# A change to a kernel

A Trainium2 kernel in Tile. Each change is traced through the code before it is run; then its result is given, and at the end why.

## The inputs

From the reference program:

~~~python
kernel_name = 'mk_conv_seq_d2_conv_nchw128_68a323'
~~~

The reference program's inputs, by name, type and shape:

~~~text
x: float32 [4, 128, 128, 128]
L0_conv_ln1_g: float32 [128]
L0_conv_ln1_b: float32 [128]
L0_conv_w_qkv: float32 [128, 384]
L0_conv_w_out: float32 [128, 128]
L0_conv_b_out: float32 [128]
L0_conv_ln2_g: float32 [128]
L0_conv_ln2_b: float32 [128]
L0_conv_w_p0: float32 [128, 256]
L0_conv_b_p0: float32 [256]
L0_conv_dw_k: float32 [256, 1, 5, 5]
L0_conv_bn_g: float32 [256]
L0_conv_bn_b: float32 [256]
L0_conv_w_p2: float32 [256, 128]
L0_conv_b_p2: float32 [128]
L1_conv_w1: float32 [128, 128, 3, 3]
L1_conv_w2: float32 [128, 128, 3, 3]
L1_conv_gamma1: float32 [128]
L1_conv_beta1: float32 [128]
L1_conv_gamma2: float32 [128]
L1_conv_beta2: float32 [128]
~~~

## The kernel

This version passes the check below. Parts that the changes do not touch are left out, as marked.

~~~python
from contextlib import ExitStack, nullcontext
import concourse.bass as bass
import concourse.tile as tile
from concourse import bass_isa, mybir
from concourse.masks import make_identity
from concourse._compat import with_exitstack
F32 = mybir.dt.float32
F8 = mybir.dt.float8e4
AF = mybir.ActivationFunctionType
ALU = mybir.AluOpType
AX = mybir.AxisListType
P = 128
HEADS = 4
HD = P // HEADS
RS = 16
STEP = RS - 2
NR = (P - RS) // STEP + 1
NT = RS * RS
RB = 4
LB = 8
NBLK = P // RB
NU2 = NBLK // 2
QW = P + 2
LN_EPS = 1e-5
BN_EPS = 1e-5
ROUND = 12582912.0
N_TAPS = 25
MAX_SCORE = 64.0
GR = 16
CW = P // 2
KD = 2 * (GR + 4)
NCK = 8
NG = P // GR + 1
UW = 4 * NG * CW - CW
MANUAL = {mybir.EngineType.PE, mybir.EngineType.Activation, mybir.EngineType.DVE, mybir.EngineType.SP}
def row_chunks(start, stop, n=RB):
    return [(r, min(n, stop - r)) for r in range(start, stop, n)]
# ... lines 38 to 65 left out
):
    nc = tc.nc
    B = x.shape[0]
    PSUM = bass.MemoryType.PSUM
    tag = "s" if safe else "f"
    const = ctx.enter_context(tc.tile_pool(name=f"const_{tag}", bufs=1))
    dram = ctx.enter_context(
        tc.tile_pool(name=f"dram_{tag}", bufs=1, space=bass.MemoryType.DRAM)
    )
    xf_d = [dram.tile([P, P * P], F32, name=f"xf_d{b}") for b in range(B)]
    y2_d = [dram.tile([4 * GR, P, NG, CW], F32, name=f"y2_d{b}") for b in range(B - 1)]
    y2_d.append(dram.tile([4 * GR, NG, P, CW], F32, name=f"y2_d{B - 1}"))
    cv_d = [dram.tile([P // GR, 2 * P, GR * P], F32, name=f"cv_d{b}") for b in range(B - 1)]
    cv_d.append(dram.tile([2 * P, GR * P * P // GR], F32, name=f"cv_d{B - 1}"))
    dw_d = [
        dram.tile([NCK, 2, 2 * n, 3 * 8 * 32], F32, name=f"dw_d{m}") for m, n in enumerate((2 * GR, KD - 2 * GR))
    ]
    pad_d = dram.tile([2 * GR + 3, 7, 2 * P], F32, name="pad_d")
    band_d = dram.tile([32, 3, KD, 2 * P], F32, name="band_d")
    c1_d = [dram.tile([P, P * P], F32, name=f"c1_d{b}") for b in range(B - 1)]
    id_d = [dram.tile([P, P * P], F32, name=f"id_d{b}") for b in range(B)]
    vectors, used = const.tile([P, 25], F32, name="vectors"), [0]
    def vector(v, name):
        n = v.shape[0] // P
        t = vectors[:, used[0] : used[0] + n]
        used[0] += n
        nc.sync.dma_start(out=t, in_=v.rearrange("(h p) -> p h", p=P))
        return t
    nc.scalar.preload_act_table_set("natural_log_exp_and_others")
    ident = const.tile([P, P], F32, name="ident")
    make_identity(nc, ident)
    ones = const.tile([P, HD], F32, name="ones")
# ... lines 98 to 101 left out
    wqkv = const.tile([P, 3 * P], F32, name="wqkv")
    nc.sync.dma_start(out=wqkv, in_=w_qkv)
    g1, b1 = vector(ln1_g, "g1"), vector(ln1_b, "b1")
    wo = const.tile([P, P], F32, name="wo")
# ... lines 106 to 108 left out
    wp0 = const.tile([P, 2, P], F32, name="wp0")
    nc.sync.dma_start(out=wp0, in_=w_p0.rearrange("p (h m) -> p h m", h=2))
    bp0 = vector(b_p0, "bp0")
    with (
        tc.tile_pool(name=f"prep_{tag}", bufs=1) as prep,
        tc.tile_pool(name=f"ps_p_{tag}", bufs=1, space=PSUM) as ps_p,
    ):
        center = prep.tile([P, P], F32, name="center")
        nc.vector.tensor_scalar(center, ident, -1.0 / P, None, ALU.add)
        nc.vector.tensor_scalar(wqkv[:, :P], wqkv[:, :P], float(HD) ** -0.5, None, ALU.mult)
        pb = ps_p.tile([P, 8], F32, name="pb")
        nc.tensor.matmul(pb[:, 0:1], wqkv[:, :P], b1, start=True, stop=True)
        nc.vector.tensor_copy(qb, pb[:, 0:1])
        bv = prep.tile([P, 1], F32, name="bv")
# ... lines 123 to 131 left out
        for w in (wqkv, wp0.rearrange("p h m -> p (h m)")):
            n = w.shape[1]
            pw = ps_p.tile([P, 3 * P], F32, name="pw")
# ... lines 135 to 140 left out
    stp = sctx.enter_context(tc.tile_pool(name=f"st0_{tag}", bufs=1))
    st0 = stp.tile([P, NCK, 2, 4, len(units), 6], F32, name="st0")
    mvp = stp.tile([P, 2, NCK * 2 * 4], F32, name="mvp")
    def chunk_stats(k):
        flat = st0[:, k].rearrange("p a j n s -> p (a j) (n s)")
        for m in range(8):
            nc.vector.bn_aggr(mvp[:, :, m // 4 * 4 * NCK + 4 * k + m % 4], flat[:, m, :])
    U = 2 * RB * P
    pixel_units = [(b, k) for b in range(B) for k in range(NU2)]
    lctx, ld, loaded = ctx.enter_context(ExitStack()), [], {}
    def pixels(k):
        return slice(k * U, (k + 1) * U)
    def load(n):
        b, k = pixel_units[n]
        cv = ld[0].tile([P, 2, U], F32, name="cv")
        src, px = (cv_d[b][k // 2], pixels(k % 2)) if b < B - 1 else (cv_d[b], pixels(k))
        nc.sync.dma_start(out=cv, in_=src.rearrange("(h p) n -> p h n", p=P)[:, :, px])
        loaded[n] = [cv]
    def load_xf(n):
        b, k = pixel_units[n]
        xf = ld[0].tile([P, U], F32, name="xfl")
        if b < B - 1:
            nc.sync.dma_start(out=xf, in_=xf_d[b][:, pixels(k)])
        else:
            nc.sync.dma_start(
                out=xf.rearrange("p (g c) -> p g c", c=P),
                in_=xf_d[b].rearrange("p (g r c) -> p g r c", r=GR, c=P)[:, :, k, :],
            )
        loaded[n].append(xf)
    def first_loads():
        for n in range(2):
            load(n)
            load_xf(n)
    with ExitStack() as actx:
        pool = lambda name, bufs, **k: actx.enter_context(
            tc.tile_pool(name=f"{name}_{tag}", bufs=bufs, **k)
# ... lines 177 to 185 left out
        pool = lambda name, bufs: bctx.enter_context(tc.tile_pool(name=f"{name}_{tag}", bufs=bufs))
        xp, yp, sums = pool("xp", 2), pool("yp", 2), pool("sums", 1)
        att, attn_t, attn_v = pool("att", 2 if safe else 4), pool("attn_t", 2), pool("attn_v", 2)
        y2t = [[y2p.tile([P, RB, 2, CW], F32, name=f"y2_{h}{n}") for n in range(2)] for h in range(2)]
        ut_ = [up.tile([P, UW], F32, name=f"u{n}") for n in range(3)]
        wt_ = [up.tile([P, 3, 8, 32], F32, name=f"w{n}") for n in range(3)]
        for w in wt_:
            nc.gpsimd.memset(w, 0.0)
        def turned(ring):
            ring.append(ring.pop(0))
            return ring[-1]
        stores = []
        xb, xr, yr, qs, kr, ob = {}, {}, {}, {}, {}, {}
        def scratch(n):
            return turned(ut_)[:, :n]
        def rows_in(b, g, m, n):
            d = y2_d[b][m : m + n, g] if b == B - 1 else y2_d[b][m : m + n, :, g]
            return d.rearrange("m p x -> p m x")
        def band_matrices():
            held = {}
            def zeros():
                zero = scratch(28 * CW)
                nc.gpsimd.memset(zero, 0.0)
                held["rows"] = rows = scratch(2 * N_TAPS).rearrange("p (h t) -> p h t", h=2)
                nc.sync.dma_start(out=rows, in_=dw_k.rearrange("(h p) o i j -> p h (o i j)", p=P))
                n = (2 * GR + 3) * 7 * 2 * P // P
                nc.sync.dma_start(
                    out=pad_d.rearrange("y x c -> (y x c)").rearrange("(p n) -> p n", p=P),
                    in_=zero[:, :n],
                )
                held["zero"] = zero
            def edge(b, m, n, g):
                nc.gpsimd.dma_start(
                    out=rows_in(b, g, m, n), in_=held["zero"][:, : n * CW].rearrange("p (n x) -> p n x", x=CW)
                )
            def turned_taps():
                held["taps"] = taps = scratch(2 * P)[:N_TAPS]
                pm = ps_m.tile([P, 2, P], F32, name="pm")[:N_TAPS]
                for h in range(2):
                    nc.tensor.transpose(pm[:, h], held["rows"][:, h], ident)
                nc.vector.tensor_copy(taps, pm.rearrange("p h c -> p (h c)"))
            def padded_taps():
                for dy in range(5):
                    nc.sync.dma_start(
                        out=pad_d[GR - 1 + dy, 1:6, :], in_=held["taps"][5 * dy : 5 * dy + 5, :]
                    )
            def by_outputs(ro):
                for eo in range(2):
                    nc.sync.dma_start(
                        out=band_d[2 * ro + eo].rearrange("s (r e) c -> r s (e c)", e=2),
                        in_=bass.AP(
                            pad_d.tensor,
                            pad_d[GR - 1 - ro, 1 - eo, 0:1].offset,
                            [[7 * 2 * P, GR + 4], [4 * P, 3], [1, 4 * P]],
                        ),
                    )
            def load(c, s):
                by_m = scratch(32 * 64)[:KD].rearrange("p (m c) -> p m c", m=32)
                nc.sync.dma_start(
                    out=by_m, in_=band_d[:, s, :, c : c + 64].rearrange("m p c -> p m c")
                )
                held[c, s] = by_m
# ... lines 248 to 269 left out
            def several(*steps):
                def run_all():
                    for s in steps:
                        s()
                return run_all
# ... lines 275 to 282 left out
            for ro in range(GR):
                steps.append(several(*each(edge, edges[ro : ro + 1]), lambda ro=ro: by_outputs(ro)))
            steps += [lambda: None, lambda: load(*pieces[0])]
            def clear():
                for t in ut_:
                    nc.gpsimd.memset(t, 0.0)
            for n, p in enumerate(pieces):
                steps.append(
                    several(lambda p=p: turn(*p, 0), *each(load, pieces[n + 1 : n + 2]))
                )
                steps.append(lambda p=p: turn(*p, 1))
            steps.append(clear)
            return steps
        def quantised(n, w):
            q = const.tile([P, 9, P], F8, name=f"wq{n}")
            ks = const.tile([P, 1], F32, name=f"kscale{n}")
            wq.append(q)
            kscale.append(ks)
            held = {}
            def load():
                held["w"] = scratch(9 * P)
                nc.sync.dma_start(out=held["w"], in_=w)
            def largest():
                am = small.tile([P, 1], F32, name="am", bufs=2)
                nc.vector.tensor_reduce(am, held["w"], AX.X, ALU.max, apply_absolute_value=True)
                held["row"] = row = rowp.tile([4, 256], F32, name="row")
                store(row[0:1, :P].rearrange("a p -> p a"), am)
            def spread():
                row = held["row"]
                held["am"] = dev.tile([P, 256], F32, name="rstd")[:, :P]
                nc.sync.dma_start(out=held["am"], in_=bass.AP(row.tensor, row.offset, [[0, P], [1, P]]))
            def scales():
                alpha = held["alpha"] = small.tile([P, 1], F32, name="alpha", bufs=2)
                nc.vector.tensor_reduce(alpha, held["am"], AX.X, ALU.max)
                nc.vector.tensor_scalar(alpha, alpha, 1e-12, None, ALU.add)
                nc.vector.tensor_scalar(ks, alpha, 1.0 / 105.0, None, ALU.mult)
                held["ra"] = small.tile([P, 1], F32, name="ra", bufs=2)
                nc.vector.reciprocal(held["ra"], alpha)
            def clip():
                nc.vector.tensor_scalar(held["w"], held["w"], held["ra"], 1.0, ALU.mult, ALU.min)
            def widen():
                nc.vector.tensor_scalar(held["w"], held["w"], -1.0, 7.0, ALU.max, ALU.mult)
            def to_int():
                nc.vector.tensor_scalar(held["w"], held["w"], ROUND, None, ALU.add)
            def to_f8():
                nc.vector.tensor_scalar(
                    q.rearrange("p t o -> p (t o)"), held["w"], ROUND, None, ALU.subtract, saturate=False
                )
            def clip_all():
                scales()
                clip()
            return [load, largest, spread, clip_all, widen, to_int, to_f8]
        def selector(room):
            sel = room[:, : 4 * P].rearrange("p (q m) -> p q m", m=P)
            firsts = ident[:, 0:P:32]
            nc.vector.tensor_copy(
                sel, bass.AP(firsts.tensor, firsts.offset, [firsts.ap[0], firsts.ap[1], [0, P]])
            )
            return sel
        def normalise(src, n, sel=None):
            held = {}
            w = n // 4
            def squares():
                held["sq"] = sq = work.tile([P, LB * P], F32, name="sq")
                nc.scalar.activation(sq[:, :n], src(), AF.Square)
            def variance():
                ps = ps_m.tile([P, 2, 256], F32, name="pm")
# ... lines 350 to 355 left out
                held["rstd"] = rstd = dev.tile([P, 256], F32, name="rstd")
# ... lines 357 to 362 left out
            def deviation():
                rstd = held.pop("rstd")[:, :w]
                nc.scalar.activation(rstd, rstd, AF.Ln, bias=eps_t)
                nc.scalar.activation(rstd, rstd, AF.Exp, scale=-0.5)
                if sel is not None:
                    held["rstd"] = rstd
                    return
                held["row"] = row = rowp.tile([4, 256], F32, name="row")
                nc.scalar.dma_start(out=row[:, :w], in_=rstd[0:P:32, :])
            def spread():
                if sel is not None:
                    rstd = held.pop("rstd")
                    held["all"] = [ps_m.tile([P, 2, n // 4], F32, name="pm") for _ in range(2)]
# ... lines 376 to 379 left out
                    held["xn"] = xnp.tile([P, LB * P], F32, name="xn")
                    return
                row = held.pop("row")
                held["xn"] = xn = xnp.tile([P, LB * P], F32, name="xn")
# ... lines 384 to 387 left out
            def scaled():
                xn = held.pop("xn")
                halves = [xn[:, hh * n // 2 : (hh + 1) * n // 2] for hh in range(2)]
                for hh, t in enumerate(halves):
                    by = held["all"][hh].rearrange("p q w -> p (q w)") if sel is not None else t
                    nc.vector.tensor_tensor(t, by, src()[:, hh * n // 2 : (hh + 1) * n // 2], ALU.mult)
                return halves
            return squares, variance, deviation, spread, scaled
        def store(out, in_):
            stores.append((out, in_))
        def flush(n, engine=nc.sync):
            for out, in_ in stores[:n]:
                engine.dma_start(out=out, in_=in_)
            del stores[:n]
        def product(out, w, v):
            for q in range(4):
                m = slice(32 * q, 32 * q + 32)
                nc.tensor.matmul(out[m], w[:, m], v, start=True, stop=True)
        def rows_of(t, r, n):
            return t[:, r : r + n, :].rearrange("p r c -> p (r c)")
        def windows(a, n):
            a = a[:, : n * P]
            return bass.AP(a.tensor, a.offset, [a.ap[0], [STEP, NR], [P, n], [1, RS]])
        def load_rows(pool, name, t, r, n):
            b, i = bands[t]
            xt = pool.tile([P, LB * P], F32, name=name)
            nc.sync.dma_start(
                out=xt[:, : n * P].rearrange("p (r c) -> p r c", c=P),
                in_=x[b, :, i * STEP + r : i * STEP + r + n, :],
            )
            return xt
        def row_blocks(t):
            return row_chunks(0 if bands[t][1] == 0 else 2, RS, LB)
        def load_ahead(t, n):
            if t + 1 < len(bands):
                nxt = row_blocks(t + 1)[n]
                xb[t + 1, nxt[0]] = load_rows(xp, "xt", t + 1, *nxt)
        def ln1_begin(t):
            b, i = bands[t]
            qs[t] = yp.tile([P, RS, P], F32, name="q")
            if i:
                nc.gpsimd.tensor_copy(rows_of(qs[t], 0, 2), rows_of(qs[t - 1], RS - 2, 2))
            for held, name in ((yr, "yr"), (kr, "kr")):
                held[t] = yp.tile([P, NR, RS, RS], F32, name=name)
                if i:
                    nc.gpsimd.tensor_copy(
                        held[t][:, :, 0:2, :], held[t - 1][:, :, RS - 2 :, :]
                    )
        def ln1_chunks(t, sel=None):
            chunks = []
            for at, (r, n) in enumerate(row_blocks(t)):
# ... lines 439 to 442 left out
                def second(r=r, n=n, at=at, held=held, scaled=scaled):
                    held["xn"] = scaled()
                    load_ahead(t, at)
                    for hh in range(2):
                        nc.gpsimd.tensor_copy(
                            yr[t][:, :, r + hh * n // 2 : r + (hh + 1) * n // 2, :],
                            windows(held["xn"][hh], n // 2),
                        )
                def project(m, hh, r=r, n=n // 2, held=held):
                    r = r + hh * n
                    pm = ps_m.tile([P, 512], F32, name="pm")
                    product(pm[:, : n * P], wqkv[:, m * P : (m + 1) * P], held["xn"][hh])
                    if m:
                        nc.scalar.copy(kr[t][:, :, r : r + n, :], windows(pm, n))
                    else:
                        nc.scalar.activation(
                            rows_of(qs[t], r, n), pm[:, : n * P], AF.Identity, bias=qb
                        )
                chunks.append(
                    [squares, variance, deviation, spread, second]
                    + [lambda p=project, m=m, hh=hh: p(m, hh) for hh in range(2) for m in range(2)]
                )
            return chunks
        def post_begin(t):
            b, i = bands[t]
            rows = RS if i == NR - 1 else STEP
            o = ob[t]
            if i:
                nc.gpsimd.tensor_tensor(o[:, 0:2, :], o[:, 0:2, :], ob[t - 1][:, RS - 2 :, :], ALU.add)
                nc.gpsimd.tensor_scalar(o[:, 0:2, :], o[:, 0:2, :], 0.5, 1.0, ALU.mult, ALU.mult)
            seam = o[:, :rows, STEP : STEP * NR].rearrange("p r (j c) -> p r j c", c=STEP)[:, :, :, 0:2]
            nc.gpsimd.tensor_scalar(seam, seam, 0.5, 1.0, ALU.mult, ALU.mult)
        def finished(t):
            return row_chunks(0, RS if bands[t][1] == NR - 1 else STEP, LB)
        def fetch(t, n):
            xr[t, n] = load_rows(rp, "xr", t, *finished(t)[n])
        def post_chunks(t, sel=None):
            b, i = bands[t]
            chunks = []
            for at, (r, n) in enumerate(finished(t)):
# ... lines 483 to 486 left out
                def project(hh, r=r, n=n, at=at, held=held):
                    if hh == 0:
                        held["xf"] = xfp.tile([P, LB * P], F32, name="xf")
                    px = slice(hh * n // 2 * P, (hh + 1) * n // 2 * P)
                    pm = ps_m.tile([P, 512], F32, name="pm")
                    po = pm[:, : n // 2 * P]
                    product(po, wo, rows_of(ob[t], r + hh * n // 2, n // 2))
                    nc.vector.scalar_tensor_tensor(
                        held["xf"][:, px], po, bo, xr[t, at][:, px], ALU.add, ALU.add
                    )
                    if hh:
# ... lines 498 to 501 left out
                def second(held=held, scaled=scaled):
                    held["xn"] = scaled()
                def p0(h, hh, r=r, n=n // 2, held=held):
                    row = i * STEP + r + hh * n
                    pm = ps_m.tile([P, 512], F32, name="pm")
                    product(pm[:, : n * P], wp0[:, h, :], held["xn"][hh])
                    y = y2t[h].pop(0)
                    y2t[h].append(y)
                    nc.scalar.activation(
                        y[:, :n],
# ... lines 512 to 515 left out
                    for a, z in ((0, cut), (cut, n)):
                        if z > a:
# ... lines 518 to 521 left out
                            )
                chunks.append(
                    [lambda p=project: p(0), lambda p=project: p(1), squares, variance, deviation, spread, second]
                    + [lambda p=p0, h=h, hh=hh: p(h, hh) for hh in range(2) for h in range(2)]
                )
            return chunks
        def spread(t):
            halves = [t[64 * half + 1 : 64 * half + 64 : 8] for half in range(2)]
            return t[0:P:2], t[1:P:8], halves
        def weights(wt, k, jj, dma):
            for d, out in zip(dw_d, spread(wt.rearrange("p s c m -> p (s c m)"))):
                dma(out=out, in_=d[k, jj])
        def depthwise(outs, wt, ut, n):
            for j in range(n // 4):
                for s, (a, z) in ((1, (0, CW)), (0, (1, CW)), (2, (0, CW - 1))):
                    for half in range(2):
                        hs = slice(64 * half, 64 * half + 64)
                        for q in range(4):
                            c = 4 * j + q
                            nc.tensor.matmul(
                                outs[half][32 * q : 32 * q + 32, j, :, a:z],
                                wt[hs, s, c, :], ut[hs, :, c, a + s - 1 : z + s - 1],
                                start=(s == 1), stop=(s == 2),
                            )
        def fill(t, b, g0, ng, ch, n, first=True, second=True):
            main, _, halves = spread(t)
            parts = [(0, nc.sync, main)] if first else []
            for a, engine, out in parts + [(h, nc.gpsimd, t) for h, t in enumerate(halves) if second]:
                m, g = out.shape[0], g0 + (out is not main)
                src = y2_d[b][2 * GR * a : 2 * GR * a + m]
                if b == B - 1:
                    engine.dma_start(
                        out=out.rearrange("p g c x -> p g (c x)"),
                        in_=src[:, g : g + ng, ch : ch + n, :].rearrange("m g c x -> m g (c x)"),
                    )
                else:
                    src = src[:, ch : ch + n].rearrange("m c g x -> m (c g x)")
                    engine.dma_start(out=out, in_=src[:, CW * g : CW * g + UW])
        def result_of(b, g0, ng, half, ch, nj):
            if b < B - 1:
                return bass.AP(
                    cv_d[b].tensor, cv_d[b][g0, P * half + ch, 0:1].offset, [[CW, P], [2 * P * GR * P, ng], [1, CW]]
                )
            return bass.AP(
                cv_d[b].tensor, cv_d[b][P * half + ch, g0 * CW : g0 * CW + 1].offset,
                [[NBLK // RB * CW, P], [4 * P * P, nj], [1, ng * CW]],
            )
        def conv_steps(n, ahead=2):
            b, g0, ng = units[n]
            nc_ = min(8, 32 // ng)
            nk = NCK if ng == P // GR else NCK // 2
            tiles = [(k, jj, c) for k in range(nk) for jj in range(2) for c in range(0, 8, nc_)]
            steps, U, W = [], {}, {}
            nj = nc_ // 4
            def load(at):
                k, jj, c = tiles[at]
                if c == 0:
                    W[k, jj] = turned(wt_)
                    weights(W[k, jj], k, jj, nc.sync.dma_start)
                if b < B - 1:
                    t = scratch(UW)
                    U[at] = bass.AP(t.tensor, t.offset, [t.ap[0], [CW, ng], [NG * CW, nc_], [1, CW]])
                    fill(t, b, 0, ng, 16 * k + 8 * jj + c, nc_)
                    return
                ut = scratch(ng * nc_ * CW)
                U[at] = ut = ut.rearrange("p (g c x) -> p g c x", g=ng, c=nc_)
                fill(ut, b, g0, ng, 16 * k + 8 * jj + c, nc_)
            def products(at):
                k, jj, c0 = tiles[at]
                ut, wt = U.pop(at), W[k, jj]
                pc = [ps_m.tile([P, nj, ng, CW], F32, name="pm") for _ in range(2)]
                depthwise(pc, wt[:, :, c0:], ut, nc_)
                for half in range(2):
                    cv = cp.tile([P, nj, ng, CW], F32, name="c")
# ... lines 596 to 604 left out
            def begin():
                for at in range(ahead):
                    load(at)
            steps.append(begin)
            for at in range(len(tiles)):
                def one(at=at):
                    if at + ahead < len(tiles):
                        load(at + ahead)
                    products(at)
                steps.append(one)
            return steps
        def score_banks(at, ng):
            sc = ps_s.tile([P, 2, 2, NT], F32, name=f"sc{at % 2}")
            return [
                sc[:, half].rearrange("p a n -> p (a n)").rearrange("p (j g x) -> p j g x", g=ng, x=CW)
                for half in range(2)
            ]
        def conv_rest(n, pool, next_loads):
            b = B - 1
            whole = [[(NCK // 2 + i // 2, i % 2, c, P // GR) for c in (0, 4)] for i in range(NCK)]
            parts = [[(i // 2, i % 2, 0, P // GR // 2)] for i in range(NCK)]
            groups = whole[:1]
            for i in range(NCK):
                groups += whole[i + 1 : i + 2] + parts[i : i + 1]
            tiles = [item for group in groups for item in group]
            ahead = 6
            U, W = {}, {}
            def load(at, g, m, main=True, halo=True):
                k, jj, c, ng = tiles[at]
                fill(U[at][:, g : g + m], b, P // GR - ng + g, m, 16 * k + 8 * jj + c, 32 // ng, main, halo)
            def begin(at):
                k, jj, c, ng = tiles[at]
                U[at] = turned(us)[:, : 32 * CW].rearrange("p (g c x) -> p g c x", g=ng, c=32 // ng)
                if c == 0:
                    W[k, jj] = turned(ws)
                    weights(W[k, jj], k, jj, nc.gpsimd.dma_start)
            us, ws = list(ut_), list(wt_)
            for n_ in range(ahead - len(us)):
                us.append(pool.tile([P, 32 * CW], F32, name=f"ur{n_}"))
                ws.append(pool.tile([P, 3, 8, 32], F32, name=f"wr{n_}"))
                for t in (us[-1], ws[-1]):
                    nc.gpsimd.memset(t, 0.0)
            for at in range(ahead):
                begin(at)
                load(at, 0, tiles[at][3] - 1, halo=False)
                load(at, 0, tiles[at][3] - 2, main=False)
            def step(at):
                k, jj, c, ng = tiles[at]
                nj = 8 // ng
                pc = score_banks(at, ng)
                depthwise(pc, W[k, jj][:, :, c:], U[at], 4 * nj)
                for half in range(2):
                    cv = pool.tile([P, nj * ng, CW], F32, name="cr", bufs=7)
                    nc.scalar.copy(
                        cv.rearrange("p n x -> p (n x)"), pc[half].rearrange("p j g x -> p (j g x)")
                    )
                    for j in range(2):
                        at_, unit = (2 * jj + c // 4, n - 1 + j) if nj == 1 else (2 * jj + j, n)
                        nc.vector.bn_stats(
                            st0[:, k, half, at_, unit, :], cv[:, 4 * j : 4 * j + 4].rearrange("p n x -> p (n x)")
                        )
                    (nc.sync, nc.scalar)[half].dma_start(
                        out=result_of(b, P // GR - ng, ng, half, 16 * k + 8 * jj + c, nj),
                        in_=cv.rearrange("p (j g) x -> p j (g x)", j=nj),
                    )
            def run_all():
                for at in range(ahead):
                    ng = tiles[at][3]
                    load(at, ng - 1, 1, halo=False)
                    load(at, ng - 2, 2, main=False)
                for at in range(len(tiles)):
                    k, jj, c, ng = tiles[at]
                    step(at)
                    if jj and c == 8 - 32 // ng:
                        chunk_stats(k)
                    if at + ahead < len(tiles):
                        begin(at + ahead)
                        load(at + ahead, 0, tiles[at + ahead][3])
                    if at == len(tiles) - 4:
                        next_loads()
                warm = pool.tile([P, 1], F32, name="warm")
                nc.scalar.activation(warm, eps_t, AF.Gelu)
            return run_all
        def attention(t):
            b, i = bands[t]
            S = {}
            def begin():
                ob[t] = op.tile([P, RS, P], F32, name="ob")
            def queries(j, hs, r=0, n=RS):
                return qs[t][hs, r : r + n, j * STEP : j * STEP + RS]
            def region(src, j):
                return src[t][:, j].rearrange("p r c -> p (r c)")
            def values_in(j):
                two = range(j, min(j + 2, NR))
                pv = ps_m.tile([P, 2, 2, P], F32, name="pm")
                for m in range(len(two)):
                    for c in range(2):
                        product(
                            pv[:, m, c, :], region(yr, j + m)[:, c * P : (c + 1) * P], wqkv[:, 2 * P :]
                        )
                v = attn_v.tile([P, 2, 2, P], F32, name="v")
                nc.scalar.copy(v[:, : len(two)], pv[:, : len(two)])
                for m in range(len(two)):
                    S["v", j + m] = v[:, m]
            def scores(j):
                sc = [ps_s.tile([P, 2, 2, NT], F32, name=f"sc{p}") for p in range(2)]
                for kc in range(2):
                    for h in range(HEADS):
                        hs = slice(h * HD, (h + 1) * HD)
                        nc.tensor.matmul(
                            sc[h // 2][:, h % 2, kc, :].rearrange("p (r c) -> p r c", c=RS),
                            region(kr, j)[hs, kc * P : (kc + 1) * P], queries(j, hs),
                            start=True, stop=True,
                        )
                S["pt", j] = []
                for p in range(2):
                    pt = att.tile([P, 2, 2, NT], F32, name="pt")
                    nc.scalar.activation(pt, sc[p], AF.Exp)
                    S["pt", j].append(pt)
            def halves(j):
                S["sm", j] = []
                for p in range(2):
                    sm = sums.tile([P, 2, NT], F32, name=f"sm{p}")
                    pt = S["pt", j][p]
                    add = nc.vector.tensor_tensor if p else nc.gpsimd.tensor_tensor
                    add(sm, pt[:, :, 0, :], pt[:, :, 1, :], ALU.add)
                    S["sm", j].append(sm)
            def scores_safe(j):
                S["pt", j] = [att.tile([P, 2, 2, NT], F32, name="pt") for p in range(2)]
                qt = attn_t.tile([P, NT], F32, name="rd")
                nc.vector.tensor_copy(
                    qt.rearrange("p (r c) -> p r c", c=RS), queries(j, slice(0, P))
                )
                for h in range(HEADS):
                    hs = slice(h * HD, (h + 1) * HD)
                    sc = ps_s.tile([P, 2, 2, NT], F32, name=f"sc{h % 2}")
# ... lines 741 to 746 left out
                    nmax = small.tile([P, 2], F32, name="nmax")
                    nc.vector.tensor_reduce(nmax, sc[:, 0], AX.X, ALU.max, negate=True)
                    pr = attn_t.tile([P, 2, NT], F32, name="pr")
                    den = small.tile([P, 2], F32, name="den")
# ... lines 751 to 756 left out
                    for c in range(2):
                        nc.gpsimd.tensor_scalar(
                            pr[:, c, :], pr[:, c, :], den[:, c : c + 1], 1.0, ALU.mult, ALU.mult
                        )
# ... lines 761 to 766 left out
            def values(j):
                pt, v = S.pop(("pt", j)), S.pop(("v", j))
                po = ps_o.tile([P, 2, NT], F32, name="po")
                for kc in range(2):
                    for h in range(HEADS):
                        hs = slice(h * HD, (h + 1) * HD)
                        nc.tensor.matmul(
                            po[hs, 0, :], v[:, kc, hs], pt[h // 2][:, h % 2, kc, :],
                            start=(kc == 0), stop=(kc == 1),
                        )
                if not safe:
                    sm = S.pop(("sm", j))
                    for h in range(HEADS):
                        hs = slice(h * HD, (h + 1) * HD)
                        nc.tensor.matmul(
                            po[hs, 1, :], ones, sm[h // 2][:, h % 2, :], start=True, stop=True
                        )
                o, po_ = ob[t], po[:, 0, :].rearrange("p (r c) -> p r c", c=RS)
                new = o[:, :, j * STEP + 2 if j else 0 : j * STEP + RS]
                part = attn_t.tile([P, RS, 2], F32, name="part")
                if safe:
                    nc.vector.tensor_copy(new, po_[:, :, 2 if j else 0 :])
                    if j:
                        nc.vector.tensor_copy(part, po_[:, :, 0:2])
                else:
                    rd = sums.tile([P, NT], F32, name="rd")
                    nc.vector.reciprocal(rd, po[:, 1, :])
                    rd_ = rd.rearrange("p (r c) -> p r c", c=RS)
                    nc.vector.tensor_tensor(new, po_[:, :, 2 if j else 0 :], rd_[:, :, 2 if j else 0 :], ALU.mult)
                    if j:
                        nc.vector.tensor_tensor(part, po_[:, :, 0:2], rd_[:, :, 0:2], ALU.mult)
                if j:
                    seam = o[:, :, j * STEP : j * STEP + 2]
                    nc.gpsimd.tensor_tensor(seam, seam, part, ALU.add)
            begin()
            if safe:
                return scores_safe, lambda j: None, values_in, values
            return scores, halves, values_in, values
        def beside(t, sel=None):
# ... lines 806 to 809 left out
            if t >= 2:
                b, i = bands[t - 2]
                if i == NR - 1 and b < B - 1:
                    todo.extend(conv_steps(b))
                    share[0] = NR
                elif b == B - 1 and i == 4:
                    todo.extend(conv_steps(B - 1))
            fresh = len(todo) > had
# ... lines 818 to 855 left out
        def run(steps):
            for s in steps:
                if s:
                    n = len(stores)
                    s()
                    flush(n)
        T = len(bands)
# ... lines 863 to 872 left out
        wp2 = const.tile([P, 2, P], F32, name="wp2")
# ... lines 874 to 877 left out
        with nullcontext() if safe else tc.manual_schedule(engines=MANUAL):
# ... lines 879 to 883 left out
            for t in range(T):
# ... lines 885 to 888 left out
                for j, side in enumerate(beside(t)):
# ... lines 890 to 893 left out
                    halves(j)
                    if j == 0 and t:
                        post_begin(t - 1)
                    run(side[1])
                    if j % 2 == 0:
                        values_in(j)
                    run(side[2])
                    run(side[3])
                    last = lambda j=j, values=values: values(j)
            last()
            flush(len(stores))
            post_begin(T - 1)
            bctx.close()
            late = actx.enter_context(tc.tile_pool(name=f"late_{tag}", bufs=1, reuse_waits="tile"))
            ld.append(lctx.enter_context(
                tc.tile_pool(name=f"ld_{tag}", bufs=3, side="right", reuse_waits="tile")
            ))
            assert not todo
# ... lines 912 to 915 left out
            run(beside(T, selector(late.tile([P, 4 * P], F32, name="sel"))))
            flush(len(stores))
            rest()
    def affine(mean, var, n, gamma, beta, name):
        rs = const.tile([P, n], F32, name=f"rs{name}")
        nc.vector.tensor_scalar(rs, var, BN_EPS, None, ALU.add)
        nc.gpsimd.tensor_tensor(rs, rs, mhalf[:, :n], ALU.pow)
        scale = const.tile([P, n], F32, name=f"scale{name}")
        nc.vector.tensor_tensor(scale, rs, gamma, ALU.mult)
        shift = const.tile([P, n], F32, name=f"shift{name}")
        nc.vector.tensor_tensor(shift, mean, scale, ALU.mult)
        nc.vector.tensor_tensor(shift, beta, shift, ALU.subtract)
        return scale, shift
    def batchnorm(st, gamma, beta, ks, times, name):
        mv = const.tile([P, 2], F32, name=f"mv{name}")
        ks2 = const.tile([P, 1], F32, name=f"ks2{name}")
        gk = const.tile([P, 2], F32, name=f"gk{name}")
        bt = const.tile([P, 1], F32, name=f"bt{name}")
        at = B * NBLK - 8
        def before():
            nc.vector.tensor_tensor(ks2, ks, ks, ALU.mult)
            for n, sign in enumerate((1.0, -1.0)):
                nc.vector.tensor_scalar(gk[:, n : n + 1], gamma, ks, sign * times, ALU.mult, ALU.mult)
            nc.vector.tensor_scalar(bt, beta, times, None, ALU.mult)
        def most():
            nc.vector.bn_aggr(mv, st[:, :at, :].rearrange("p c s -> p (c s)"))
            half = at * RB * P / 2.0
            for n in range(2):
                e = st[:, at - 1, 3 * n : 3 * n + 3]
                nc.vector.memset(e[:, 0:1], half)
                nc.vector.tensor_copy(e[:, 1:2], mv[:, 0:1])
                nc.vector.tensor_scalar(e[:, 2:3], mv[:, 1:2], half, None, ALU.mult)
        def rest():
            nc.vector.bn_aggr(mv, st[:, at - 1 :, :].rearrange("p c s -> p (c s)"))
            rs = const.tile([P, 1], F32, name=f"rs{name}")
            nc.vector.tensor_scalar(rs, mv[:, 1:2], ks2, BN_EPS, ALU.mult, ALU.add)
            nc.gpsimd.tensor_tensor(rs, rs, mhalf[:, :1], ALU.pow)
            scale = const.tile([P, 2], F32, name=f"scale{name}")
            nc.vector.tensor_scalar(scale, gk, rs, None, ALU.mult)
            shift = const.tile([P, 1], F32, name=f"shift{name}")
            nc.vector.scalar_tensor_tensor(
                shift, mv[:, 0:1], scale[:, 1:2], bt, ALU.mult, ALU.add
            )
            return scale[:, 0:1], shift
        return before, most, rest
    mv0 = const.tile([P, 2, 2], F32, name="mv0")
    with (
        nullcontext() if safe else tc.manual_schedule(engines=MANUAL),
        tc.tile_pool(name=f"bn0_{tag}", bufs=1) as bn0,
        tc.tile_pool(name=f"ps_q_{tag}", bufs=1, space=PSUM) as ps_q,
    ):
        nk = NCK * 2 * 4
        mv = mvp
        sq = bn0.tile([P, nk], F32, name="sqp")
        nc.vector.tensor_tensor(sq, mv[:, 0, :], mv[:, 0, :], ALU.mult)
        nc.vector.tensor_tensor(mv[:, 1, :], mv[:, 1, :], sq, ALU.add)
        all1 = bn0.tile([P, 1], F32, name="all1")
        nc.vector.memset(all1, 1.0 / 32)
        pq = ps_q.tile([P, 2, 2], F32, name="pq")
        ex = bn0.tile([P, 2, nk, 4], F32, name="ex")
# ... lines 976 to 990 left out
        sq0 = bn0.tile([P, 2], F32, name="sq0")
# ... lines 992 to 995 left out
    if not safe:
        with (
            tc.tile_pool(name="prep2", bufs=1) as prep,
            tc.tile_pool(name="ps_p2", bufs=1, space=PSUM) as ps_p,
        ):
            sq = prep.tile([P, 2 * P], F32, name="sq")
            nc.vector.tensor_tensor(sq, wqkv[:, : 2 * P], wqkv[:, : 2 * P], ALU.mult)
            all1 = prep.tile([P, P], F32, name="all1")
            nc.vector.memset(all1, 1.0)
            pn = ps_p.tile([P, 2 * P], F32, name="pn")
            nc.tensor.matmul(pn, all1, sq, start=True, stop=True)
            norm = prep.tile([P, 2 * HEADS], F32, name="norm")
            nc.vector.tensor_reduce(
                norm, pn.rearrange("p (h d) -> p h d", d=HD), AX.X, ALU.add
            )
            mask = prep.tile([P, HEADS], F32, name="mask")
            nc.vector.tensor_reduce(
                mask, ident.rearrange("p (h d) -> p h d", d=HD), AX.X, ALU.add
            )
            qb2 = prep.tile([P, 1], F32, name="qb2")
            nc.vector.tensor_tensor(qb2, qb, qb, ALU.mult)
            nc.vector.tensor_scalar(mask, mask, qb2, None, ALU.mult)
            pq = ps_p.tile([P, HEADS], F32, name="pq")
            nc.tensor.matmul(pq, all1, mask, start=True, stop=True)
            bound = prep.tile([P, HEADS], F32, name="bound")
            nc.vector.tensor_scalar(bound, norm[:, :HEADS], float(P), None, ALU.mult)
            nc.vector.tensor_tensor(bound, pq, bound, ALU.add)
            nc.vector.tensor_tensor(bound, bound, norm[:, HEADS:], ALU.mult)
            top = prep.tile([P, 1], F32, name="top")
# ... lines 1025 to 1028 left out
    st1 = const.tile([P, B * NBLK, 6], F32, name="st1")
    st2 = const.tile([P, B * NBLK, 6], F32, name="st2")
    q1p = ctx.enter_context(tc.tile_pool(name="q1p", bufs=1))
    def padded(pool, name):
        q = pool.tile([P, QW, QW], F8, name=name)
        nc.gpsimd.memset(q[:, 0, :], 0.0)
        nc.gpsimd.memset(q[:, QW - 1, :], 0.0)
        nc.gpsimd.memset(q[:, 1 : QW - 1, 0:1], 0.0)
        nc.gpsimd.memset(q[:, 1 : QW - 1, QW - 1 :], 0.0)
        return q
    units = pixel_units
    convs = units[: -NU2] + [(B - 1, k % NU2) for k in range(1, NU2 + 1)]
    def rows_in(b, k):
        rows = slice(1 + 2 * RB * k, 1 + 2 * RB * (k + 1)) if b < B - 1 else slice(1 + k, 1 + k + P - GR + 1, GR)
        return q1[b][:, rows, 1 : 1 + P]
    def conv3x3(pool, b, k, w):
        pc = pool.tile([P, 2, RB, P], F32, name="pc")
        for h in range(2):
            for t in range(9):
                dy, dx = divmod(t, 3)
                r = dy + ((2 * k + h) * RB if b < B - 1 else k + h * P // 2)
                rows = slice(r, r + RB) if b < B - 1 else slice(r, r + P // 2 - GR + 1, GR)
                nc.tensor.matmul(
                    pc[:, h], w[:, t, :], q1[b][:, rows, dx : dx + P],
                    start=(t == 0), stop=(t == 8),
                )
        return pc.rearrange("p h r c -> p h (r c)")
    def stats_of(st, n, pc):
        for h in range(2):
            nc.vector.bn_stats(st[:, 2 * n + h, :], pc[:, h])
    def to_int(q, a):
        nc.vector.tensor_scalar(
            q, a.rearrange("p (r c) -> p r c", c=P), ROUND, None, ALU.subtract, saturate=False
        )
    c1_s = q1p.tile([P, P * P], F32, name="c1_s")
# ... lines 1064 to 1066 left out
    def gelu_stage():
        with (
            lctx,
            tc.tile_pool(name="bw", bufs=2, reuse_waits="tile") as bw,
            tc.tile_pool(name="ps_b", bufs=2, space=PSUM, reuse_waits="tile") as ps_b,
            tc.tile_pool(name="ps_c", bufs=2, space=PSUM, reuse_waits="tile") as ps_c,
        ):
            stores = []
            def gelus(n):
                for px in (slice(0, U // 2), slice(U // 2, U)) if n == 0 else (slice(0, U),):
                    cv = loaded[n][0][:, :, px]
                    for h in range(2):
                        nc.scalar.activation(
                            cv[:, h], cv[:, h], AF.Gelu, bias=sh0[:, h : h + 1], scale=sc0[:, h : h + 1]
                        )
                    nc.scalar.activation(cv, cv, AF.Gelu)
            def second_projection(n):
                b, k = units[n]
                cv, xf = loaded.pop(n)
                pb = ps_b.tile([P, 2, RB * P], F32, name="pb")
# ... lines 1087 to 1092 left out
                y = bw.tile([P, U], F32, name="y")
                odd_even = lambda t: t.rearrange("p (n e) -> p n e", e=2)
                pb_ = pb.rearrange("p m n -> p (m n)").rearrange("p (r e c) -> p r e c", e=2, c=P // 2)
                for e in range(2):
                    nc.vector.scalar_tensor_tensor(
                        odd_even(y)[:, :, e], pb_[:, :, e, :] if b < B - 1 else pb[:, e], bp2,
                        odd_even(xf)[:, :, e], ALU.add, ALU.add,
                    )
                a = bw.tile([P, U], F32, name="a")
                nc.gpsimd.tensor_scalar(a, y, 1.0, 0.0, ALU.min, ALU.max)
                stores.append((id_d[b][:, pixels(k)], y))
                return a
            def quantise(n, a):
                b, k = units[n]
                nc.vector.tensor_scalar(a, a, 15.0, ROUND, ALU.mult, ALU.add)
                to_int(rows_in(b, k), a)
            def keep(b, k, pc):
                c = c1_s[:, pixels(k)] if b == B - 1 else bw.tile([P, U], F32, name="c1")
                nc.scalar.copy(c, pc.rearrange("p h n -> p (h n)"))
                if b < B - 1:
                    stores.append((c1_d[b][:, pixels(k)], c))
            gelus(0)
            before1()
# ... lines 1116 to 1139 left out
    def last_stages():
        with (
            tc.tile_pool(name="fp", bufs=3, reuse_waits="tile") as fp,
            tc.tile_pool(name="zp", bufs=4, reuse_waits="tile") as zp,
            tc.tile_pool(name="idp", bufs=8, reuse_waits="tile") as idp,
            tc.tile_pool(name="ps_d", bufs=4, space=PSUM, reuse_waits="tile") as ps_d,
        ):
# ... lines 1147 to 1151 left out
            def load_first(n):
                b, k = units[n]
                if b == B - 1:
                    firsts[n] = c1_s[:, pixels(k)]
                else:
                    firsts[n] = fp.tile([P, U], F32, name="c1l")
                    nc.sync.dma_start(out=firsts[n], in_=c1_d[b][:, pixels(k)])
            def load_id(at):
                b, k = units[order[at]]
                idt[at] = idp.tile([P, U], F32, name="idt")
                nc.sync.dma_start(out=idt[at], in_=id_d[b][:, pixels(k)])
# ... lines 1163 to 1192 left out
            for at, n in enumerate(order):
                b, k = units[n]
                pc = conv3x3(ps_d, b, k, wq[1]).rearrange("p h n -> p (h n)") if b < B - 1 else c1_s[:, pixels(k)]
                z = zp.tile([P, U], F32, name="z")
# ... lines 1197 to 1212 left out
def conv_seq_kernel(tc: tile.TileContext, *args: bass.AP):
    nc = tc.nc
    with tc.tile_pool(name="flag", bufs=1) as fp:
        flag = fp.tile([1, 1], mybir.dt.int32, name="flag")
        layers(tc, False, flag, *args)
        large = nc.values_load(flag[0:1, 0:1])
        with tc.If(large > 0):
            layers(tc, True, flag, *args)
_INS = [
# ... lines 1222 to 1226 left out
def kernel(**inputs):
# ... lines 1228 to 1234 left out
    for name in _INS:
# ... lines 1236 to 1241 left out
        args.append(nc.dram_tensor(f"in_{name}_dram", a.shape, _mybir.dt.from_np(a.dtype), kind="ExternalInput").ap())
    args.append(nc.dram_tensor("out_0_dram", tuple(inputs["x"].shape), _mybir.dt.float32, kind="ExternalOutput").ap())
# ... lines 1244 to 1248 left out
~~~

## The check

Each version is built for the chip and then run in the instruction-level simulator with its race detector on. The run must end, and the outputs must be finite and agree with the reference within bounds. A version can fail by a data race, a semaphore race, a deadlock, NaN or inf, wrong values, a read of memory that it has not written, or a refusal by the build. The simulator fills memory that was never written with NaN and refuses most reads of bytes that still belong to an earlier tile. Tile gives a tile its slot at its first write; tiles of one tag take their slots in the order in which the code first writes them, while other ready work may be reordered; a deadlock over slots is found when the kernel is built.

## Change 1, to the kernel above

~~~diff
--- before.py
+++ after.py
@@ -463,15 +463,15 @@
                     + [lambda p=project, m=m, hh=hh: p(m, hh) for hh in range(2) for m in range(2)]
                 )
             return chunks
-        def post_begin(t):
+        def post_begin(t, engine=nc.gpsimd):
             b, i = bands[t]
             rows = RS if i == NR - 1 else STEP
             o = ob[t]
             if i:
-                nc.gpsimd.tensor_tensor(o[:, 0:2, :], o[:, 0:2, :], ob[t - 1][:, RS - 2 :, :], ALU.add)
-                nc.gpsimd.tensor_scalar(o[:, 0:2, :], o[:, 0:2, :], 0.5, 1.0, ALU.mult, ALU.mult)
+                engine.tensor_tensor(o[:, 0:2, :], o[:, 0:2, :], ob[t - 1][:, RS - 2 :, :], ALU.add)
+                engine.tensor_scalar(o[:, 0:2, :], o[:, 0:2, :], 0.5, 1.0, ALU.mult, ALU.mult)
             seam = o[:, :rows, STEP : STEP * NR].rearrange("p r (j c) -> p r j c", c=STEP)[:, :, :, 0:2]
-            nc.gpsimd.tensor_scalar(seam, seam, 0.5, 1.0, ALU.mult, ALU.mult)
+            engine.tensor_scalar(seam, seam, 0.5, 1.0, ALU.mult, ALU.mult)
         def finished(t):
             return row_chunks(0, RS if bands[t][1] == NR - 1 else STEP, LB)
         def fetch(t, n):
@@ -627,7 +627,7 @@
             for i in range(NCK):
                 groups += whole[i + 1 : i + 2] + parts[i : i + 1]
             tiles = [item for group in groups for item in group]
-            ahead = 6
+            ahead = 7
             U, W = {}, {}
             def load(at, g, m, main=True, halo=True):
                 k, jj, c, ng = tiles[at]
@@ -639,15 +639,19 @@
                     W[k, jj] = turned(ws)
                     weights(W[k, jj], k, jj, nc.gpsimd.dma_start)
             us, ws = list(ut_), list(wt_)
-            for n_ in range(ahead - len(us)):
-                us.append(pool.tile([P, 32 * CW], F32, name=f"ur{n_}"))
-                ws.append(pool.tile([P, 3, 8, 32], F32, name=f"wr{n_}"))
-                for t in (us[-1], ws[-1]):
-                    nc.gpsimd.memset(t, 0.0)
+            us += [pool.tile([P, 32 * CW], F32, name=f"ur{n_}") for n_ in range(3)]
+            us.append(op.tile([P, RS, P], F32, name="ob").rearrange("p r c -> p (r c)"))
+            ws += [pool.tile([P, 3, 8, 32], F32, name=f"wr{n_}") for n_ in range(3)]
             for at in range(ahead):
+                if at >= len(ut_):
+                    nc.gpsimd.memset(us[0], 0.0)
+                if tiles[at][2] == 0 and len(W) >= len(wt_):
+                    nc.gpsimd.memset(ws[0], 0.0)
                 begin(at)
                 load(at, 0, tiles[at][3] - 1, halo=False)
                 load(at, 0, tiles[at][3] - 2, main=False)
+            for t in ws[: len(ws) - len(W)]:
+                nc.gpsimd.memset(t, 0.0)
             def step(at):
                 k, jj, c, ng = tiles[at]
                 nj = 8 // ng
@@ -902,7 +906,7 @@
                     last = lambda j=j, values=values: values(j)
             last()
             flush(len(stores))
-            post_begin(T - 1)
+            post_begin(T - 1, nc.vector)
             bctx.close()
             late = actx.enter_context(tc.tile_pool(name=f"late_{tag}", bufs=1, reuse_waits="tile"))
             ld.append(lctx.enter_context(
~~~

### Trace

1. The diff, hunk by hunk.
- Hunk 1: `post_begin` takes an `engine` argument, default `nc.gpsimd`; three instructions on `ob[t]` and `ob[t - 1]` use it.
- Hunk 2: `ahead` in `conv_rest` goes from 6 to 7; it sets the prefetch depth over `us`, `ws`, `U`, `W`.
- Hunk 3: `us` gets three `ur` tiles and one tile of tag `ob` from pool `op`, viewed `[P, 2048]`; `ws` gets three `wr` tiles; the memsets move into the prefetch loop and into a loop after it.
- Hunk 4: the last `post_begin(T - 1)` runs on `nc.vector`.

2. The tile list. `whole[i]` holds `(4 + i // 2, i % 2, c, 8)` for c = 0, 4; `parts[i]` holds `(i // 2, i % 2, 0, 4)`. The order is whole0, whole1, part0, whole2, part1, ..., whole7, part6, part7, 24 tiles. With the key (k, jj):
- at 0, 1: (4,0) c 0, 4; at 2, 3: (4,1); at 4: (0,0); at 5, 6: (5,0); at 7: (0,1); at 8, 9: (5,1); at 10: (1,0); at 11, 12: (6,0); at 13: (1,1); at 14, 15: (6,1); at 16: (2,0); at 17, 18: (7,0); at 19: (2,1); at 20, 21: (7,1); at 22: (3,0); at 23: (3,1).

3. The `us` ring has 3 + 3 + 1 = 7 entries, equal to `ahead`. `turned` returns the old head, so tile at uses entry at mod 7. `begin(at + ahead)` follows `step(at)`, so it refills the entry just consumed: `begin(7)` takes entry 0 after `step(0)`, `begin(13)` takes entry 6 after `step(6)`, `begin(23)` takes entry 2 after `step(16)`. No unread entry is overwritten. The `ob` view is RS·P = 2048 columns and `[:, : 32 * CW]` asks for 32·64 = 2048, which fits exactly.

4. Are the new `us` entries zero before use? `fill` writes only `t[0:P:2]` and `t[64 * half + 1 : 64 * half + 64 : 8]`, while `depthwise` reads all 64 partitions of `hs`. The read of an unwritten partition would be refused even under a zero weight. At at = 3 three turns are done, so `us[0]` is `ur0`; at 4 `ur1`, at 5 `ur2`, at 6 the `ob` tile. `if at >= len(ut_): nc.gpsimd.memset(us[0], 0.0)` clears each just before `begin(at)` turns it. All four are written whole before their loads.

5. The `ws` ring has 6 entries: w0, w1, w2, wr0, wr1, wr2. In the prefetch, c is 0 at at = 0, 2, 4, 5. `len(W)` before them is 0, 1, 2, 3. Only at 5 meets `len(W) >= len(wt_)`, and then `ws[0]` is wr0, cleared and taken by (5,0). After the loop `len(W)` is 4 and the ring reads wr1, wr2, the three old entries, wr0; `ws[: 6 - 4]` clears wr1 and wr2. The three old entries keep the zeros of `for w in wt_: nc.gpsimd.memset(w, 0.0)`, since `weights` touches only the `spread` partitions.

6. Does the deeper prefetch overwrite weights still needed? Allocation numbers for c = 0 tiles: at 0→0, 2→1, 4→2, 5→3, 7→4, 8→5, 10→6, 11→7, 13→8, 14→9, 16→10, 17→11, 19→12, 20→13, 22→14, 23→15. Allocation n reuses the entry of n − 6, and is written after `step(at - 7)`.
- n = 6, at 10, after step 3; n = 0 last read at step 1.
- n = 7, at 11, after step 4; n = 1 last read at step 3.
- n = 8, at 13, after step 6; n = 2 last read at step 4.
- n = 9, at 14, after step 7; n = 3 last read at step 6.
- n = 11, at 17, after step 10; n = 5 last read at step 9.
- n = 13, at 20, after step 13; n = 7 last read at step 12.
- n = 15, at 23, after step 16; n = 9 last read at step 15.
- The even ones 10, 12, 14 follow steps 9, 12, 15, against last reads 7, 10, 13.
The tightest margin is one step, so six entries suffice.

7. The early loads. The new prefetch tile, at 6, has ng = 8: `load(at, 0, 7, halo=False)` and `load(at, 0, 6, main=False)`, completed in `run_all` by groups 7 and 6 to 7. This covers all 8 groups for both parts, the same source groups of `y2_d[B - 1]` as at 5, for channels 84 to 87 in place of 80 to 83. Every channel of a row group is stored by `p0`, so group readiness does not depend on the channel.

8. Does the extra `ob` tile get a slot? Its first write is the memset at at = 6. The tiles of that tag before it are `ob[T - 2]` and `ob[T - 1]`. `post_begin` reads two at once, so the tag has at least two slots. The new tile takes the slot of an older tile, whose release needs all its readers. `ob[T - 2]` is read by `post_begin(T - 1)` and by `project` in `post_chunks(T - 2)`. The call of `conv_rest` stands after `post_begin(T - 1, nc.vector)`, since it needs the `late` pool. `beside` takes `bands[t - 2]` for conv steps and `post_begin(t - 1)` runs at j = 0 of band t, which puts the `project` steps of band T − 2 inside band T − 1 and those of T − 1 in `beside(T, ...)`. The `bufs` of `op`, the body of `beside` and the call itself are left out. On the printed order, every reader of `ob[T - 2]` is traced before the memset, and none waits on `conv_rest` work. `ob[T - 1]` stays live and needs only its own slot. `op` is still open: `run(beside(T, ...))` reads `ob[T - 1]` after `bctx.close()`.

9. Neighbours of the memsets on GpSimd. Each is followed by `weights(..., nc.gpsimd.dma_start)` or by `fill` DMAs into the same tile. The Trainium skill, "DMA: Bandwidth & Descriptors", states that a queue gives no ordering and only a completion semaphore does; here both name one tile, so Tile tracks the write after write and places the wait. The removed loop carried six memsets, all replaced in steps 4 and 5.

10. `post_begin` on VectorE. All operands are fp32 SBUF from partition 0, so the hang for two inputs in different quadrants, in the Trainium skill, "VectorE: DVE Perf Modes", has no trigger. `seam` has three free dims, 16 × 8 × 2 with steps 128, 14, 1, like the strided `windows` pattern. Output equals input exactly, so there is no partial overlap. The seam sums come from GpSimd in `values`, written on `ob[T - 1]`, a tracked dependency. In program order `last()` precedes these instructions and nothing earlier waits on them.

11. Space. The `late` pool still holds three `ur` and three `wr` tiles (6 − 3 before); the seventh entry borrows an existing slot, so SBUF does not grow and PSUM is untouched.

12. Weighing. Ring sizes, zeroing and operand forms close on printed lines. The riskiest new access is the write into the borrowed `ob` slot; `nc.gpsimd.memset(us[0], 0.0)` at at = 6 writes it whole under its new name, after the readers of `ob[T - 2]`. A slot deadlock remains possible only through unseen lines. The forecast is a pass.

Verdict before the run: it passes the check (chance of passing: 80 in 100).

### Result

The version passed the check. It also gave the right result on a Trainium2 chip.

## Why change 1 passed

A near version read memory that it had not written, or went out of bounds:

~~~text
RuntimeError: Attempt to read data for sbuf tensor wr1_28398 (id: 3125) accessed memory that's potentially conflicting with
  - yr_25712 (line 431, id: 2866)
~~~

From that version to this one:

~~~diff
--- before.py
+++ after.py
@@ -651,4 +651,6 @@
                 load(at, 0, tiles[at][3] - 1, halo=False)
                 load(at, 0, tiles[at][3] - 2, main=False)
+            for t in ws[: len(ws) - len(W)]:
+                nc.gpsimd.memset(t, 0.0)
             def step(at):
                 k, jj, c, ng = tiles[at]
~~~

The weak point is the first use of the three `wr` tiles. `weights` fills only the `spread` partitions, `t[0:P:2]` and `t[1:P:8]`, while `depthwise` reads `wt[hs, s, c, :]` over all 64 partitions of each half. The simulator's rule, stated in the check, is that most reads of bytes still belonging to an earlier tile are refused, so here each new tile that a matmul of `depthwise` reads over all its partitions needs a write of all of them first.

With `ahead = 7`, the prefetch meets c = 0 at at = 0, 2, 4, 5. Only at 5 has `len(W) >= len(wt_)`, so it clears `wr0` alone. The line `for t in ws[: len(ws) - len(W)]: nc.gpsimd.memset(t, 0.0)` clears the remaining 6 − 4 = 2 ring heads, `wr1` and `wr2`.

The near version lacks it. `begin(7)` turns `wr1` for (0,1), and likely a matmul of `step(7)` is the refused read: the message names `wr1_28398` over bytes of `yr_25712`, not the instruction. Before the change, `for t in (us[-1], ws[-1]): nc.gpsimd.memset(t, 0.0)` protected these reads.

On a chip (not run), `wt_[0]` and `ut_[0]` style zero padding would be lost on the weight side only; `us` rows there are zero, so finite `yr` leftovers likely multiply to zero. The passing version was confirmed on the chip itself.

The trace in hindsight. Step 5 decided it: its count of `len(W)` as 0, 1, 2, 3 and of `ws[: 6 - 4]` as `wr1` and `wr2` names the line whose absence fails the near version. Steps 7 and 8 rested on left-out lines: the stores of `p0`, the `bufs` of `op`, the body of `beside` and the call of `conv_rest`. The pass settles the slot doubt of steps 8 and 12, and the legality of the VectorE operands in step 10. Step 12 ranked the borrowed `ob` slot as riskiest; the near run broke at the `wr` clearing instead.

To carry over. When memsets of ring tiles move into a prefetch loop, count which entries the loop reaches and check that every entry first turned later is cleared whole, wherever the loads fill only some partitions that a matmul reads.
